# A change to a kernel

A Trainium2 kernel in raw Bass. Each change is traced through the code before it is run; then its result is given, and at the end why.

## The inputs

From the reference program:

~~~python
kernel_name = 'mk_lm_tower_d1_tok_ids256_r4_776bfb'
~~~

The reference program's inputs, by name, type and shape:

~~~text
x: int32 [2, 2048]
L0_tok_token_W: float32 [128, 64]
L0_tok_pe: float32 [128, 64]
L0_attn_ln1_g: float32 [64]
L0_attn_ln1_b: float32 [64]
L0_attn_qkv_w: float32 [64, 192]
L0_attn_qkv_b: float32 [192]
L0_attn_bias_table: float32 [1023]
L0_attn_scale: float32 []
L0_attn_proj_w: float32 [64, 64]
L0_attn_proj_b: float32 [64]
L0_attn_ln2_g: float32 [64]
L0_attn_ln2_b: float32 [64]
L0_ffn_Wg: float32 [64, 8]
L0_ffn_bg: float32 [8]
L0_ffn_bias: float32 [8]
L0_ffn_W1: float32 [8, 64, 128]
L0_ffn_b1: float32 [8, 128]
L0_ffn_W2: float32 [8, 128, 64]
L0_ffn_b2: float32 [8, 64]
~~~

## The kernel

This version passes the check below. Parts that the changes do not touch are left out, as marked.

~~~python
from contextlib import ExitStack
import concourse.bass as bass
from concourse import mybir
F32 = mybir.dt.float32
F16 = mybir.dt.float16
BF16 = mybir.dt.bfloat16
I32 = mybir.dt.int32
U32 = mybir.dt.uint32
ALU = mybir.AluOpType
ACT = mybir.ActivationFunctionType
AX = mybir.AxisListType
P = 128
VOCAB = 128
D = 64
SEQS, LEN = 2, 2048
ROWS = LEN // P
TABLE = 1023
FIRST = LEN // 2
SEP_ID, PAD_ID = 13, 1
# ... lines 20 to 25 stand in the diff
HSCALE = 32.0
YSCALE = HSCALE * XSCALE
TOE = 1408
TOE_FLAT = TOE - 1024
NQ = 4
HALF = NQ * P
JBLK = FIRST // P
FIRST_BLOCK = (0, 2, 6, 10, 14)
SIZE = (2, 4, 4, 4, 4)
# ... lines 35 to 41 stand in the diff
IDS = 257
W1W = EXPERTS * HID + EXPERTS
C_G2, C_B2, C_PB, C_GB, C_SC = 3 * D, 4 * D, 5 * D, 6 * D, 6 * D + 2 * EXPERTS
VECS = C_SC + 1
C_PROJ, C_G1, C_B1 = 3 * D, 4 * D, 4 * D + 1
QW = 4 * D + 2
def build(nc, x, token_w, vecs, qkv, bias_table, w1g, w2b1, b2, out):
    ids_dram = nc.dram_tensor("ids_scratch", (SEQS, LEN), BF16, kind="Internal").ap()
    with ExitStack() as ctx:
        def sb(name, shape, dt=F32):
            return ctx.enter_context(nc.sbuf_tensor(name, shape, dt))
        def sem(name):
            return ctx.enter_context(nc.semaphore(name))
        bank = [ctx.enter_context(nc.psum_tensor(f"bank{i}", [P, 512], F32)) for i in range(8)]
        iota_row = sb("iota_row", [P, P])
        iota_h = sb("iota_h", [P, P], F16)
        iota_p = sb("iota_p", [P, 1])
        ident = sb("ident", [P, P])
        ident_h = sb("ident_h", [P, P], F16)
# ... lines 61 to 66 stand in the diff
        is_sep = sb("is_sep", [ROWS, P])
# ... lines 68 to 86 stand in the diff
        qkv_sb = sb("qkv_sb", [D + 1, QW])
        gb_sum = sb("gb_sum", [P, EXPERTS])
# ... lines 89 to 95 left out
        b2_row = sb("b2_row", [1, EXPERTS * D])
        b2_rest = sb("b2_rest", [1, EXPERTS * D])
        b2_part = sb("b2_part", [1, 3, EXPERTS * D], BF16)
        b2_k = sb("b2_k", [3, EXPERTS * D], BF16)
# ... lines 100 to 102 left out
        vy = sb("vy", [P, 3, D])
        vstat = sb("vstat", [P, 3, 6])
        vmv = sb("vmv", [P, 3, 2])
        vvar = sb("vvar", [P, 3])
        vrs = sb("vrs", [P, 3])
        hvT = sb("hvT", [D + 1, IDS])
        qT = sb("qT", [D, IDS])
        kT = sb("kT", [D, IDS])
        vT = sb("vT", [D, IDS])
        vp = sb("vp", [P, 3, D + 1])
# ... lines 113 to 115 left out
        vh_skip = sb("vh_skip", [1, D + 1])
        v_sel = sb("v_sel", [8, 8, D + 1])
        cnt_late = sb("cnt_late", [P, SEQS])
# ... lines 119 to 127 stand in the diff
        eg = sb("eg", [P, GW])
        eg_hi = sb("eg_hi", [P, GW], F16)
# ... lines 130 to 133 left out
        sk_a = sb("sk_a", [P, 8])
        sk_p = sb("sk_p", [P, 8])
# ... lines 136 to 143 left out
        on = sb("on", [P, MAXB, D])
# ... lines 145 to 168 left out
        fin_part = sb("fin_part", [P, 3, 3, D], BF16)
        looked = sb("looked", [P, SEQS, 8, D])
# ... lines 171 to 177 stand in the diff
        s_ident = sem("s_ident")
        s_ids = sem("s_ids")
# ... lines 180 to 195 stand in the diff
        s_hl = sem("s_hl")
        s_hT = sem("s_hT")
        s_hTsb = sem("s_hTsb")
        s_qkv = sem("s_qkv")
        s_qsb = sem("s_qsb")
        s_ksb = sem("s_ksb")
        s_vproj = sem("s_vproj")
        s_vp = sem("s_vp")
# ... lines 204 to 212 left out
        s_b2p = sem("s_b2p")
        s_m = sem("s_m")
        s_a = sem("s_a")
        s_asb = sem("s_asb")
        s_p = sem("s_p")
        s_sk = sem("s_sk")
        s_skp = sem("s_skp")
# ... lines 220 to 232 left out
        s_lgread = sem("s_lgread")
# ... lines 234 to 275 left out
            def link(self, ins):
                self.n += 1
                ins.then_inc(self.s, 1)
                self.eng.wait_ge(self.s, self.n)
        block = ctx.enter_context(nc.Block())
# ... lines 281 to 294 stand in the diff
            sp.wait_ge(s_b2p, 1)
            sp.dma_start(b2_k[:], b2_part[:]).then_inc(loads["b2_k"], 16)
            stores = 0
            def store(dst, src):
                sp.dma_start(dst, src).then_inc(s_out, 16)
# ... lines 300 to 302 left out
            for u in range(1, UNITS):
                sp.wait_ge(s_fin, u + 1)
# ... lines 305 to 312 left out
                if u == 3:
                    for s in range(SEQS):
                        sp.wait_ge(s_looked, s + 1)
                        store(out[s, 0:FIRST, :].rearrange("(n p) d -> p n d", p=P), looked[:, s, :, :])
                    sp.wait_ge(s_looked, 3)
                    store(out[1, FIRST:FIRST + 1, :], looked1[:])
                    stores += 3
            sp.wait_ge(s_out, 16 * stores)
        @block.gpsimd
        def _(pool):
# ... lines 323 to 326 left out
            pool.iota(iota_p[:], [[0, 1]], base=0, channel_multiplier=1,
                      allow_small_or_imprecise_dtypes=True).then_inc(s_const, 1)
# ... lines 329 to 343 stand in the diff
                link(pool.tensor_copy(dst(1), left))
                link(pool.tensor_tensor(left, left, dst(1), ALU.subtract))
# ... lines 346 to 351 stand in the diff
                pool.wait_ge(loads["w2"], 16)
                pool.tensor_scalar(b1_col[:], w2_sb[:, EXPERTS * D:], HSCALE, 0.0, ALU.mult, ALU.add)
                pool.wait_ge(loads["w1"], 16)
                link(pool.tensor_scalar(w1_sb[:], w1_sb[:], XSCALE, 0.0, ALU.mult, ALU.add))
                link(pool.tensor_copy(w1_hi[:], w1_sb[:]))
                pool.tensor_tensor(w1_lo[:], w1_sb[:], w1_hi[:], ALU.subtract).then_inc(s_w1s, 1)
            def table_values():
                pool.wait_ge(s_vp, 2)
# ... lines 360 to 366 stand in the diff
                pool.wait_ge(loads["w2"], 16)
                w2 = w2_sb[:, 0:EXPERTS * D]
# ... lines 369 to 374 stand in the diff
            def rsqrt2(g):
                pool.wait_ge(s_var2, g + 1)
                pool.tensor_tensor(rs2[:, 0:SIZE[g]], var2[:, 0:SIZE[g]], neghalf[:, 0:SIZE[g]], ALU.pow).then_inc(s_rs2, 1)
            def fin_parts(step):
                src = fin_all[:, 0:3, :]
# ... lines 380 to 387 left out
                    link(pool.tensor_tensor(rest3, rest3, fin_part[:, 1], ALU.subtract))
                else:
# ... lines 390 to 396 stand in the diff
            rsqrt2(3); low(2, 5); low(2, 6); low(2, 7); fin_parts(0); fin_parts(1); fin_parts(2)
            fin_parts(3); rsqrt1(4); low(3, 0); low(3, 1); fin_parts(4); rsqrt2(4); low(3, 2); low(3, 3)
            low(3, 4); low(3, 5); low(3, 6); low(3, 7); low(4, 0); low(4, 1); low(4, 2); low(4, 4)
# ... lines 400 to 415 stand in the diff
                act.wait_ge(s_onet, s + 1)
                act.activation(oneh_junk[:, FIRST * s:FIRST * (s + 1) + s], oneh_t[:, LEN * s + FIRST:LEN * (s + 1) + s],
                               ACT.Copy, accum_out=cnt_late[:, s:s + 1]).then_inc(s_cntlate, 1)
            def read_v():
                act.wait_ge(s_qkv, 3)
                act.copy(vT[:], bank[5][0:D, 0:IDS]).then_inc(s_qsb, 1)
            def pair_exps():
                act.wait_ge(s_gmax, 1)
                for n, (a, b) in enumerate(((S0, S1), (S1, SK), (SK, GW))):
                    act.activation(eg[:, a:b], bank[6][:, a:b], ACT.Exp, bias=gmax[:, n:n + 1]).then_inc(s_eg, 1)
            def read_turned_exps():
                act.wait_ge(s_egT, 1)
                act.copy(egT[:, 0:2, :], bank[3][:, 0:2 * P].rearrange("p (s d) -> p s d", d=P))
                act.copy(egT[0:1, 2, :], bank[3][0:1, 2 * P:3 * P]).then_inc(s_egTsb, 1)
            def squares(g):
                act.wait_ge(s_u, g + 1)
                if g >= 1:
                    act.wait_ge(s_var1, g)
                act.activation(usq[:, 0:SIZE[g], :], bank[3][:, 0:SIZE[g] * (D + 1)].rearrange("p (b d) -> p b d", d=D + 1),
                               ACT.Square).then_inc(s_usq, 1)
            def score_tile(t):
                act.wait_ge(s_a, t + 1)
                if t >= 2:
                    act.wait_ge(s_p, t - 1)
                act.copy(a_sb[:, t % 2, :], bank[A_BANK[t]][:, :]).then_inc(s_asb, 1)
            def read_turned(g):
                act.wait_ge(s_xT, g + 1)
                if g >= 2:
                    act.wait_ge(s_z, EXPERTS * (g - 1))
                act.copy(xT[:, g % 2, 0:P * SIZE[g]], bank5h[:, 0:P * SIZE[g]]).then_inc(s_xTsb, 1)
            def hidden(k, e):
# ... lines 447 to 460 left out
            def choice_exp(g):
                act.wait_ge(s_gd, g + 1)
                act.activation(ge[:, 0:SIZE[g]], gd[:, 0:SIZE[g]], ACT.Exp).then_inc(s_ge, 1)
            def read_look(n):
                act.wait_ge(s_look, n + 1)
                if n < 2:
# ... lines 467 to 473 stand in the diff
            hidden(1, 1); hidden(1, 2); hidden(1, 3); hidden(1, 4); hidden(1, 5); squares(3)
            read_turned(2); hidden(1, 6); hidden(1, 7); hidden(2, 0); hidden(2, 1); choice_exp(2)
            hidden(2, 2); score_tile(3); hidden(2, 3); hidden(2, 4); hidden(2, 5); hidden(2, 6)
            hidden(2, 7); read_turned(3); squares(4); hidden(3, 0); hidden(3, 1); hidden(3, 2)
# ... lines 478 to 482 left out
        def _(dve):
# ... lines 484 to 486 left out
            dve.wait_ge(s_const, 1)
            dve.tensor_scalar(ident_b[:], iota_row[:], iota_p[:, 0:1], None, ALU.is_equal)
            dve.tensor_copy(iota_h[:], iota_row[:])
            dve.tensor_scalar(pmask[:], iota_p[:], 1.0, None, ALU.min).then_inc(s_ident, 1)
            dve.tensor_scalar(ident[:], iota_row[:], iota_p[:, 0:1], None, ALU.is_equal)
            dve.tensor_scalar(ident_h[:], iota_row[:], iota_p[:, 0:1], None, ALU.is_equal).then_inc(s_ident, 1)
            dve.wait_ge(loads["ids"], 16)
            link(dve.tensor_copy(ids_f[:], ids_i[:]))
            dve.tensor_scalar(is_sep[:], ids_f[:, 0, :], float(SEP_ID), float(SKIP_ID - PAD_ID), ALU.is_equal, ALU.mult)
            link(dve.tensor_scalar(is_pad[:], ids_f[:, 1, :], float(PAD_ID), None, ALU.is_equal))
# ... lines 497 to 505 stand in the diff
            def row_stats(src, stats, means, var, n, mul, add, signal):
# ... lines 507 to 512 left out
                dve.tensor_scalar(var[:], means[:, :, 1], mul, add, ALU.mult, ALU.add).then_inc(signal, 1)
            def centre(dst, src, means, n):
# ... lines 515 to 562 stand in the diff
            def read_counts():
                dve.wait_ge(s_cnt, 1)
# ... lines 565 to 580 stand in the diff
            def skip_columns():
# ... lines 582 to 590 stand in the diff
                    ins = dve.tensor_reduce(gmax[:, n:n + 1], bank[6][:, a:b], AX.X, ALU.max)
                link(ins)
# ... lines 593 to 599 stand in the diff
                link(dve.tensor_reduce(vsum[:], vp[:, :, 0:D], AX.X, ALU.add))
                link(dve.tensor_scalar(vmean[:], vsum[:], 1.0 / D, None, ALU.mult))
                dve.tensor_tensor(vp[:, :, 0:D], vp[:, :, 0:D], vmean[:].unsqueeze(2).to_broadcast([P, 3, D]),
                                  ALU.subtract).then_inc(s_vp, 1)
            def split_exps():
# ... lines 605 to 618 stand in the diff
                dve.wait_ge(s_asb, t + 1)
                dve.scalar_tensor_tensor(pT[:, t, :], bank[M_BANK[t]][:, :], flat_w[:, s, half:half + 1],
                                         a_sb[:, t % 2, :], ALU.add, ALU.mult).then_inc(s_p, 1)
# ... lines 622 to 626 left out
            def rows_a(g):
                m = SIZE[g]
                dve.wait_ge(s_usq, g + 1)
                dve.tensor_scalar(deps[:, 0:m], usq[:, 0:m, D], EPS, None, ALU.mult)
                link(dve.tensor_reduce(uss[:, 0:m], usq[:, 0:m, 0:D], AX.X, ALU.add))
                dve.scalar_tensor_tensor(var1[:, 0:m], uss[:, 0:m], 1.0 / D, deps[:, 0:m], ALU.mult, ALU.add).then_inc(s_var1, 1)
            def rows_b(g):
                m, u, h, hg = parts_of(g)
                dve.wait_ge(s_rs1, g + 1)
                link(rescale(on[:, 0:m], u[:, :, 0:D], rs1[:, 0:m], m))
                link(dve.tensor_tensor(og[:, 0:m], on[:, 0:m], bcast(vec[:, C_G2:C_G2 + D], [P, m, D], 1), ALU.mult))
                dve.tensor_tensor(hg, og[:, 0:m], h, ALU.add).then_inc(s_h2, 1)
            def rows_b2(g):
                m, u, h, hg = parts_of(g)
                dve.wait_ge(s_h2, g + 1)
                row_stats(hg, stat, mv[:, 0:m], var2[:, 0:m], m, 1.0 / (XSCALE * XSCALE), EPS / (XSCALE * XSCALE), s_var2)
                link(centre(xc[:, 0:m], hg, mv[:, 0:m], m))
# ... lines 644 to 678 left out
            def weigh(n):
                u, i = unit_of(n)
                dve.wait_ge(s_y, n + 1)
                dve.tensor_tensor(prod[:, n % 2], bank[Y_BANK[n % 2]][:, :].rearrange("p (e d) -> p e d", d=D),
                                  comb[:, u % 2, i, :].unsqueeze(2).to_broadcast([P, EXPERTS, D]),
                                  ALU.mult).then_inc(s_prod, 1)
            def gather(n):
# ... lines 686 to 688 left out
                if i == SIZE[u] - 1:
                    bs = slice(FIRST_BLOCK[u], n + 1)
# ... lines 691 to 702 stand in the diff
            def low(k, e):
                n = EXPERTS * k + e
                dve.wait_ge(s_hid, n + 1)
                if k >= 2:
# ... lines 707 to 715 stand in the diff
            rows_b2(3); weigh(2); gather(2); weigh(3); choose_b(2); gather(3); weigh(4); key_part(3)
            gather(4); weigh(5); rows_c(3); gather(5); rows_a(4); choose_a(3); weigh(6); gather(6)
            rows_b(4); rows_b2(4); weigh(7); gather(7); rows_c(4); weigh(8); gather(8); weigh(9)
# ... lines 719 to 722 left out
        def _(pe_):
            mm = pe_.matmul
            pe_.wait_ge(s_ident, 1)
            pe_.wait_ge(s_ids, 1)
            for s in range(SEQS):
# ... lines 728 to 767 stand in the diff
                                 start=(j == 0 and part == 0), stop=(j == js - 1 and part == 1))
                if j1 >= js:
                    ins.then_inc(s_m, 1)
            def scores(t):
                s, half = tile_s(t)
                if t == 0:
                    pe_.wait_ge(s_egs, 1)
                    pe_.wait_ge(s_skrow, 1)
# ... lines 776 to 782 stand in the diff
                ins = mm(dst, eg_lo[:, P * s:P * s + P], oneh_t[:, q0:q0 + HALF], start=False, stop=(s == 0))
                if s:
# ... lines 785 to 800 stand in the diff
                for i in range(2 * NQ):
# ... lines 802 to 809 left out
            def skip_turn():
                pe_.wait_ge(s_skp, 1)
                pe_.transpose(bank[1][0:8, 0:P], sk_p[:], ident[:]).then_inc(s_skT, 1)
# ... lines 813 to 826 left out
            def attended(b, i):
# ... lines 828 to 839 left out
                if s:
# ... lines 841 to 852 stand in the diff
                for s in range(SEQS):
                    pe_.transpose(bank[3][:, P * s:P * s + P], eg[:, P * s:P * s + P], ident[:])
                pe_.transpose(bank[3][0:1, 2 * P:3 * P], eg[:, SK - 1:SK], ident[:]).then_inc(s_egT, 1)
            def embed(g):
# ... lines 857 to 863 stand in the diff
                    embedded(FIRST_BLOCK[g] + i, i)
            def attend(b, n):
# ... lines 866 to 870 left out
                if i + n == SIZE[g]:
# ... lines 872 to 883 stand in the diff
                ins.then_inc(s_xT, 1)
            def gate(g):
# ... lines 886 to 891 left out
            def first_layer(k, e):
# ... lines 893 to 898 left out
                if n < 2:
                    pe_.wait_ge(*((s_idcol, 1), (s_skTsb, 1))[n])
# ... lines 901 to 938 left out
            def look_up(n):
                if n == 0:
                    pe_.wait_ge(s_fpart, 1)
                    pe_.wait_ge(s_lgread, UNITS)
                else:
                    pe_.wait_ge(s_looked, n)
                if n < 2:
                    for i in range(FIRST // P):
                        ins = look(bank[5][:, D * i:D * i + D], n, LEN * n + P * i, P, P * i)
# ... lines 948 to 960 stand in the diff
            first_layer(2, 2); second_layer(2); second_layer(3); first_layer(2, 3); first_layer(2, 4)
# ... lines 962 to 970 left out
def kernel(**inputs):
# ... lines 972 to 976 left out
    table = a["attn_bias_table"]
    w1 = a["ffn_W1"].transpose(1, 0, 2).reshape(D, -1)
    w1 = _np.concatenate([w1, a["ffn_Wg"]], 1)
# ... lines 980 to 1003 left out
~~~

## The check

Each version is built for the chip and then run in the instruction-level simulator with its race detector on. The run must end, and the outputs must be finite and agree with the reference within bounds. A version can fail by a data race, a semaphore race, a deadlock, NaN or inf, wrong values, a read of memory that it has not written, or a refusal by the build. The simulator fills memory that was never written with NaN and refuses most reads of bytes that still belong to an earlier tile. The race detector takes semaphore waits and drains, with what follows from them, as order. Queue order serves between TensorE's matmuls and transposes, except in the row-tile case below; on another engine it does not order a compute instruction's write after an earlier compute instruction's read, whatever the distance. It also counts as data races, when nothing orders them, two engines on one PSUM bank and 32-partition quadrant, reads included; two matmuls from different row tiles of one tiling mode into one bank and quadrant; and two Pool instructions in which different Q7 cores both read or both write the same 16 partitions, the cores being counted from each operand's start partition. A wait on an engine's compute instruction covers its earlier compute instructions. Most reads of SBUF or PSUM bytes last written under another tensor's name are refused, padding included.

## Change 1, to the kernel above

~~~diff
--- before.py
+++ after.py
@@ -20,6 +20,7 @@
 SKIP_ID = 128
 EXPERTS, HID = 8, 128
 EPS = 1e-5
+LN_ESCALE = 15 * 0.6931471805599453
 ABSENT = -1e30
 ESCALE = 32768.0
 XSCALE = 64.0
@@ -35,7 +36,6 @@
 UNITS = len(SIZE)
 BLOCKS = sum(SIZE)
 MAXB = max(SIZE)
-BY_POOL = 3
 HSLOTS = 6
 S0, S1, SK = 0, 128, 257
 GW = 386
@@ -61,6 +61,7 @@
         ident_b = sb("ident_b", [P, P], BF16)
         ones_h = sb("ones_h", [P, 1], F16)
         ones_b = sb("ones_b", [P, P], BF16)
+        ones_f = sb("ones_f", [1, P])
         neghalf = sb("neghalf", [P, 8])
         ids_i = sb("ids_i", [ROWS, SEQS, P], I32)
         ids_f = sb("ids_f", [ROWS, SEQS, P])
@@ -68,19 +69,22 @@
         is_pad = sb("is_pad", [ROWS, P])
         ids_b = sb("ids_b", [ROWS, SEQS, P], BF16)
         id_col = sb("id_col", [P, SEQS * ROWS])
+        id_colh = sb("id_colh", [P, SEQS * ROWS], F16)
         oneh_j = sb("oneh_j", [P, SEQS * JBLK, P], F16)
         skip_j = sb("skip_j", [P, ROWS], F16)
         ids_all = sb("ids_all", [P, SEQS * LEN + 1], BF16)
         oneh_t = sb("oneh_t", [P, SEQS * LEN + 1], F16)
         oneh_junk = sb("oneh_junk", [P, LEN + 1], F16)
         skip_row = sb("skip_row", [1, LEN + 1], F16)
-        table_all = sb("table_all", [P, TABLE])
+        table_part = sb("table_part", [P, 8])
         hankel = sb("hankel", [P, 1024])
-        tmax = sb("tmax", [P, 2])
+        efull = sb("efull", [P, 1024])
+        tmax = sb("tmax", [P, 1])
+        ntop = sb("ntop", [1, 1])
         nbmax = sb("nbmax", [P, 1])
         toe_hi = sb("toe_hi", [P, TOE], F16)
         toe_lo = sb("toe_lo", [P, TOE], F16)
-        flat = sb("flat", [P, 1])
+        flat = efull[:, 0:1]
         w_tok = sb("w_tok", [P, D])
         vec = sb("vec", [P, VECS])
         hv = vec[:, 0:3 * D].rearrange("p (s d) -> p s d", d=D)
@@ -119,9 +123,10 @@
         cnt = sb("cnt", [P, SEQS, 2])
         cnt_half = sb("cnt_half", [P, SEQS, 3])
         skc = sb("skc", [P, ROWS])
-        sk_half = sb("sk_half", [P, 3])
+        sk_suf = sb("sk_suf", [P, ROWS])
         flat_w = sb("flat_w", [P, SEQS, 2])
-        sk_flat = sb("sk_flat", [P, 2])
+        sk_flat = sb("sk_flat", [P, JBLK])
+        sk_w = sb("sk_w", [P, JBLK])
         absent = sb("absent", [P, 3])
         absent_d = sb("absent_d", [P, IDS], BF16)
         gmax = sb("gmax", [P, 3])
@@ -171,7 +176,8 @@
         looked1 = sb("looked1", [1, D])
         rest = sb("rest", [P, 3 * D])
         loads = {n: sem("ld_" + n) for n in (
-            "ids", "table", "hankel", "scratch", "ids_all", "w_tok", "vecs", "qkv", "w1", "w2", "b2", "b2_k")}
+            "ids", "table", "hankel", "scratch", "ids_late", "ids_early", "w_tok", "hv", "vecs", "qkv", "w1", "w2",
+            "b2", "b2_k")}
         s_const = sem("s_const")
         s_dve = sem("s_dve")
         s_pool = sem("s_pool")
@@ -180,16 +186,20 @@
         s_idT = sem("s_idT")
         s_idcol = sem("s_idcol")
         s_onej = sem("s_onej")
-        s_onejp = sem("s_onejp")
         s_cnt = sem("s_cnt")
         s_cntread = sem("s_cntread")
         s_cntlate = sem("s_cntlate")
         s_absent = sem("s_absent")
         s_onet = sem("s_onet")
         s_skrow = sem("s_skrow")
+        s_tmax = sem("s_tmax")
+        s_tmaxT = sem("s_tmaxT")
+        s_ntop = sem("s_ntop")
+        s_ntops = sem("s_ntops")
         s_nbmax = sem("s_nbmax")
         s_expb = sem("s_expb")
         s_toe = sem("s_toe")
+        s_flat = sem("s_flat")
         s_hv = sem("s_hv")
         s_vvar = sem("s_vvar")
         s_vrs = sem("s_vrs")
@@ -281,14 +291,14 @@
         @block.sync
         def _(sp):
             sp.dma_start(ids_i[:], x.rearrange("s (r p) -> r s p", p=P)).then_inc(loads["ids"], 16)
-            sp.dma_start(vec[:], vecs.partition_broadcast(P)).then_inc(loads["vecs"], 16)
-            sp.dma_start(table_all[:], bias_table[0:TABLE].partition_broadcast(P)).then_inc(loads["table"], 16)
+            sp.dma_start(table_part[:], bias_table[0:1024].rearrange("(p c) -> p c", c=8)).then_inc(loads["table"], 16)
+            sp.dma_start(hankel[:], bass.AP(bias_table.tensor, 0, [[1, P], [1, 1024]])).then_inc(loads["hankel"], 16)
             sp.wait_ge(s_ids, 1)
             sp.dma_start(ids_dram.rearrange("s (r p) -> r s p", p=P), ids_b[:]).then_inc(loads["scratch"], 16)
-            sp.dma_start(hankel[:], bass.AP(bias_table.tensor, 0, [[1, P], [1, 1024]])).then_inc(loads["hankel"], 16)
             sp.wait_ge(loads["scratch"], 16)
-            sp.dma_start(ids_all[:, 0:SEQS * LEN],
-                         ids_dram.rearrange("s n -> (s n)").partition_broadcast(P)).then_inc(loads["ids_all"], 16)
+            ids_by_seq = ids_all[:, 0:SEQS * LEN].rearrange("p (s n) -> p s n", n=LEN)
+            sp.dma_start(ids_by_seq[:, :, FIRST:], ids_dram[:, FIRST:].partition_broadcast(P)).then_inc(loads["ids_late"], 16)
+            sp.dma_start(ids_by_seq[:, :, 0:FIRST], ids_dram[:, 0:FIRST].partition_broadcast(P)).then_inc(loads["ids_early"], 16)
             sp.dma_start(w1_sb[:], w1g).then_inc(loads["w1"], 16)
             sp.dma_start(b2_row[:], b2).then_inc(loads["b2"], 16)
             sp.dma_start(w2_sb[:], w2b1).then_inc(loads["w2"], 16)
@@ -329,15 +339,15 @@
             pool.memset(neghalf[:], -0.5)
             pool.memset(vp[:], 1.0)
             pool.memset(ones_h[:], 1.0)
+            pool.memset(ones_f[:], 1.0)
             pool.memset(ones_b[:], 1.0).then_inc(s_const, 1)
             pool.wait_ge(s_const, 2)
-            for n in range(2):
-                pool.wait_ge(s_vvar, n + 1)
-                pool.tensor_tensor(vrs[:], vvar[:], neghalf[:, 0:3], ALU.pow).then_inc(s_vrs, 1)
-            pool.wait_ge(s_idcol, 1)
-            pool.wait_ge(s_ident, 1)
-            for c in range(BY_POOL):
-                pool.tensor_scalar(oneh_j[:, c, :], iota_h[:], id_col[:, c:c + 1], 0.0, ALU.is_equal, ALU.add).then_inc(s_onejp, 1)
+            pool.wait_ge(s_vvar, 1)
+            pool.tensor_tensor(vrs[:], vvar[:], neghalf[:, 0:3], ALU.pow).then_inc(s_vrs, 1)
+            pool.wait_ge(s_expb, 1)
+            pool.tensor_copy(toe_hi[:, 0:TOE_FLAT], toe_hi[:, TOE_FLAT:TOE_FLAT + 1].to_broadcast([P, TOE_FLAT]))
+            pool.wait_ge(s_toe, 1)
+            pool.tensor_copy(toe_lo[:, 0:TOE_FLAT], toe_lo[:, TOE_FLAT:TOE_FLAT + 1].to_broadcast([P, TOE_FLAT])).then_inc(s_flat, 1)
             def parts(src, dst, left):
                 link(pool.tensor_copy(dst(0), src))
                 link(pool.tensor_tensor(left, src, dst(0), ALU.subtract))
@@ -346,6 +356,7 @@
                 return pool.tensor_copy(dst(2), left)
             rest3 = rest[:].rearrange("p (s d) -> p s d", d=D)
             pool.wait_ge(s_hv, 1)
+            pool.wait_ge(loads["vecs"], 16)
             link(pool.tensor_tensor(hb[:], hv, bcast(vec[:, C_B2:C_B2 + D], [P, 3, D], 1), ALU.add))
             parts(hb[:], lambda i: h_part[:, i], rest3).then_inc(s_hb, 1)
             def w1_parts():
@@ -360,7 +371,7 @@
                 pool.wait_ge(s_absent, 1)
                 for s in range(SEQS):
                     pool.tensor_scalar(vh[:, s, :], vp[:, s, :], cnt_half[:, s, 2:3], 0.0, ALU.mult, ALU.add)
-                link(pool.tensor_scalar(vh_skip[:], vp[0:1, 2, :], sk_half[0:1, 2:3], 0.0, ALU.mult, ALU.add))
+                link(pool.tensor_scalar(vh_skip[:], vp[0:1, 2, :], sk_suf[0:1, 0:1], 0.0, ALU.mult, ALU.add))
                 pool.tensor_tensor(v_sel[:], ident[0:8, 0:8].unsqueeze(2).to_broadcast([8, 8, D + 1]),
                                    bcast(vp[0:8, 2, :], [8, 8, D + 1], 1), ALU.mult).then_inc(s_vh, 1)
             def w2_parts():
@@ -369,6 +380,14 @@
                 link(pool.tensor_scalar(w2, w2, XSCALE, 0.0, ALU.mult, ALU.add))
                 link(pool.tensor_copy(w2_hi[:], w2))
                 pool.tensor_tensor(w2_lo[:], w2, w2_hi[:], ALU.subtract).then_inc(s_w2s, 1)
+            def bias_parts():
+                pool.wait_ge(loads["b2"], 16)
+                link(pool.tensor_scalar(b2_row[:], b2_row[:], YSCALE, 0.0, ALU.mult, ALU.add))
+                link(pool.tensor_copy(b2_part[:, 0], b2_row[:]))
+                link(pool.tensor_tensor(b2_rest[:], b2_row[:], b2_part[:, 0], ALU.subtract))
+                link(pool.tensor_copy(b2_part[:, 1], b2_rest[:]))
+                link(pool.tensor_tensor(b2_rest[:], b2_rest[:], b2_part[:, 1], ALU.subtract))
+                pool.tensor_copy(b2_part[:, 2], b2_rest[:]).then_inc(s_b2p, 1)
             def rsqrt1(g):
                 pool.wait_ge(s_var1, g + 1)
                 pool.tensor_tensor(rs1[:, 0:SIZE[g]], var1[:, 0:SIZE[g]], neghalf[:, 0:SIZE[g]], ALU.pow).then_inc(s_rs1, 1)
@@ -390,7 +409,7 @@
                     pool.tensor_copy(fin_part[:, 2], rest3).then_inc(s_fpart, 1)
             def low(k, e):
                 low_part(pool, k, e).then_inc(s_lo_p, 1)
-            w1_parts(); table_values(); rsqrt1(0); rsqrt2(0); w2_parts(); rsqrt1(1); low(0, 0)
+            w1_parts(); table_values(); bias_parts(); rsqrt1(0); rsqrt2(0); w2_parts(); rsqrt1(1); low(0, 0)
             low(0, 1); low(0, 2); rsqrt2(1); low(0, 3); low(0, 4); low(0, 5); rsqrt1(2); low(0, 6)
             low(0, 7); low(1, 0); low(1, 1); rsqrt2(2); low(1, 2); low(1, 3); low(1, 4); low(1, 5)
             rsqrt1(3); low(1, 6); low(1, 7); low(2, 0); low(2, 1); low(2, 2); low(2, 3); low(2, 4)
@@ -400,16 +419,24 @@
             low(4, 6); low(4, 7)
         @block.scalar
         def _(act):
+            act.dma_start(vec[:, 0:3 * D], vecs[0:3 * D].partition_broadcast(P)).then_inc(loads["hv"], 16)
             act.dma_start(w_tok[:], token_w).then_inc(loads["w_tok"], 16)
             act.dma_start(qkv_sb[:], qkv).then_inc(loads["qkv"], 16)
+            act.dma_start(vec[:, 3 * D:], vecs[3 * D:].partition_broadcast(P)).then_inc(loads["vecs"], 16)
             act.preload_act_table(ACT.Exp)
+            def table_exps(part):
+                cols = slice(HALF * part, HALF * (part + 1))
+                src = hankel[:, HALF * (1 - part):HALF * (2 - part)][:, ::-1]
+                act.activation(toe_hi[:, TOE_FLAT + HALF * part:TOE_FLAT + HALF * (part + 1)], src, ACT.Exp, bias=nbmax[:, 0:1])
+                act.activation(efull[:, cols], src, ACT.Exp, bias=nbmax[:, 0:1]).then_inc(s_expb, 1)
+            act.wait_ge(loads["hankel"], 16)
+            act.wait_ge(s_nbmax, 1)
+            table_exps(0)
             act.wait_ge(s_hT, 1)
             act.wait_ge(loads["qkv"], 16)
             act.activation(hvT[0:D, :], bank[2][0:D, 0:IDS], ACT.Identity, bias=qkv_sb[0:D, C_B1:C_B1 + 1],
                            scale=qkv_sb[0:D, C_G1:C_G1 + 1]).then_inc(s_hTsb, 1)
-            act.wait_ge(loads["hankel"], 16)
-            act.wait_ge(s_nbmax, 1)
-            act.activation(hankel[:], hankel[:], ACT.Exp, bias=nbmax[:, 0:1]).then_inc(s_expb, 1)
+            table_exps(1)
             act.wait_ge(s_qkv, 1)
             act.copy(qT[:], bank[3][0:D, 0:IDS]).then_inc(s_qsb, 1)
             def count_late(s):
@@ -467,7 +494,7 @@
                     act.copy(looked[:, n, :, :], bank[5][:, :].rearrange("p (n d) -> p n d", d=D)).then_inc(s_looked, 1)
                 else:
                     act.copy(looked1[:], bank[5][0:1, 0:D]).then_inc(s_looked, 1)
-            count_late(0); count_late(1); read_v(); pair_exps(); read_turned_exps(); squares(0)
+            read_v(); count_late(0); count_late(1); pair_exps(); read_turned_exps(); squares(0)
             score_tile(0); read_turned(0); choice_exp(0); squares(1); hidden(0, 0); hidden(0, 1)
             hidden(0, 2); hidden(0, 3); score_tile(1); hidden(0, 4); hidden(0, 5); squares(2)
             read_turned(1); hidden(0, 6); hidden(0, 7); choice_exp(1); score_tile(2); hidden(1, 0)
@@ -497,9 +524,11 @@
             link(dve.tensor_tensor(is_pad[:], is_pad[:], is_sep[:], ALU.mult))
             dve.tensor_copy(ids_b[:, 0, :], ids_f[:, 0, :])
             dve.tensor_tensor(ids_b[:, 1, :], ids_f[:, 1, :], is_pad[:], ALU.add).then_inc(s_ids, 1)
+            dve.wait_ge(loads["table"], 16)
+            dve.tensor_reduce(tmax[:], table_part[:], AX.X, ALU.max).then_inc(s_tmax, 1)
             dve.wait_ge(s_ident, 1)
             dve.wait_ge(loads["w_tok"], 16)
-            dve.wait_ge(loads["vecs"], 16)
+            dve.wait_ge(loads["hv"], 16)
             dve.scalar_tensor_tensor(hv[:, 0, :], w_tok[:], pmask[:, 0:1], hv[:, 0, :], ALU.mult, ALU.add)
             dve.scalar_tensor_tensor(hv[:, 1, :], w_tok[:], pmask[:, 0:1], hv[:, 1, :], ALU.mult, ALU.add).then_inc(s_hv, 1)
             dve.wait_ge(s_hv, 1)
@@ -515,48 +544,51 @@
                 return dve.tensor_tensor(dst, src, means[:, :, 0].unsqueeze(2).to_broadcast([P, n, D]), ALU.subtract)
             def rescale(dst, src, rs, n):
                 return dve.tensor_tensor(dst, src, rs[:].unsqueeze(2).to_broadcast([P, n, D]), ALU.mult)
-            row_stats(hv, vstat, vmv, vvar, 3, 1.0, EPS, s_vvar)
-            link(centre(vy[:], hv, vmv, 3))
+            for i in range(3):
+                ins = dve.bn_stats(vstat[:, i, :], hv[:, i, :])
+            dve.wait_ge(s_tmaxT, 1)
+            dve.tensor_reduce(ntop[:], bank[1][0:1, 0:P], AX.X, ALU.max, negate=True).then_inc(s_ntop, 1)
+            link(ins)
+            for i in range(3):
+                ins = dve.bn_aggr(vmv[:, i, :], vstat[:, i, :])
+            link(ins)
+            dve.tensor_scalar(vvar[:], vmv[:, :, 1], 1.0 + EPS, EPS * EPS, ALU.mult, ALU.add).then_inc(s_vvar, 1)
+            dve.wait_ge(s_ntops, 1)
+            dve.tensor_scalar(nbmax[:], bank[1][:, P:P + 1], LN_ESCALE, None, ALU.add).then_inc(s_nbmax, 1)
             dve.wait_ge(s_idT, 1)
             dve.tensor_copy(id_col[:], bank[0].bitcast(BF16)[:, 0:2 * ROWS]).then_inc(s_idcol, 1)
             dve.wait_ge(s_idcol, 1)
-            dve.wait_ge(loads["table"], 16)
-            dve.tensor_reduce(tmax[:, 0:1], table_all[:, 0:512], AX.X, ALU.max)
-            dve.wait_ge(s_vrs, 1)
-            link(rescale(vy[:], vy[:], vrs, 3))
-            row_stats(vy, vstat, vmv, vvar, 3, 1.0, EPS, s_vvar)
-            link(centre(vy[:], vy[:], vmv, 3))
-            link(dve.tensor_reduce(tmax[:, 1:2], table_all[:, 512:TABLE], AX.X, ALU.max))
-            dve.wait_ge(s_vrs, 2)
-            rescale(vy[:], vy[:], vrs, 3).then_inc(s_hl, 1)
-            link(dve.tensor_reduce(nbmax[:], tmax[:], AX.X, ALU.max))
-            dve.tensor_scalar(nbmax[:], nbmax[:], -1.0, None, ALU.mult).then_inc(s_nbmax, 1)
-            dve.tensor_scalar(skip_j[:], id_col[:, ROWS:2 * ROWS], float(SKIP_ID), None, ALU.is_equal)
-            def one_hot_rows():
-                for c in range(BY_POOL, SEQS * JBLK):
+            def one_hot_rows(c0, c1):
+                for c in range(c0, c1):
                     col = c // JBLK * ROWS + c % JBLK
                     ins = dve.tensor_scalar(oneh_j[:, c, :], iota_h[:], id_col[:, col:col + 1], None, ALU.is_equal)
                 ins.then_inc(s_onej, 1)
+            def spread_values():
+                dve.wait_ge(s_vrs, 1)
+                for i in range(3):
+                    ins = dve.tensor_scalar(vy[:, i, :], hv[:, i, :], vmv[:, i, 0:1], vrs[:, i:i + 1], ALU.subtract, ALU.mult)
+                ins.then_inc(s_hl, 1)
+            def skip_blocks():
+                dve.tensor_scalar(skip_j[:], id_col[:, ROWS:2 * ROWS], float(SKIP_ID), None, ALU.is_equal).then_inc(s_onej, 1)
             def one_hot_cols(a, b):
                 return dve.tensor_scalar(oneh_t[:, a:b], ids_all[:, a:b], iota_p[:, 0:1], None, ALU.is_equal)
             def late_one_hots():
-                dve.wait_ge(loads["ids_all"], 16)
+                dve.wait_ge(loads["ids_late"], 16)
                 link(dve.tensor_copy(ids_all[:, SEQS * LEN:], ids_all[:, LEN + FIRST:LEN + FIRST + 1]))
                 link(dve.memset(ids_all[:, LEN + FIRST:LEN + FIRST + 1], float(SKIP_ID)))
                 for s in range(SEQS):
                     one_hot_cols(LEN * s + FIRST, LEN * (s + 1) + s).then_inc(s_onet, 1)
             def early_one_hots():
+                dve.wait_ge(loads["ids_early"], 16)
                 for s in range(SEQS):
                     one_hot_cols(LEN * s, LEN * s + FIRST)
+                dve.wait_ge(loads["vecs"], 16)
                 link(dve.tensor_tensor(gb_sum[:], vec[:, C_GB:C_GB + EXPERTS], vec[:, C_GB + EXPERTS:C_SC], ALU.add))
-            def toeplitz():
-                dve.wait_ge(s_expb, 1)
-                link(dve.tensor_scalar(toe_hi[:, TOE_FLAT:TOE], hankel[:, ::-1], ESCALE, None, ALU.mult))
-                link(dve.scalar_tensor_tensor(toe_lo[:, TOE_FLAT:TOE], hankel[:, ::-1], ESCALE, toe_hi[:, TOE_FLAT:TOE],
-                                              ALU.mult, ALU.subtract))
-            def toeplitz_flat():
-                dve.tensor_copy(toe_hi[:, 0:TOE_FLAT], toe_hi[:, TOE_FLAT:TOE_FLAT + 1].to_broadcast([P, TOE_FLAT]))
-                dve.tensor_copy(toe_lo[:, 0:TOE_FLAT], toe_lo[:, TOE_FLAT:TOE_FLAT + 1].to_broadcast([P, TOE_FLAT])).then_inc(s_toe, 1)
+            def toeplitz_low(part):
+                cols = slice(TOE_FLAT + HALF * part, TOE_FLAT + HALF * (part + 1))
+                dve.wait_ge(s_expb, part + 1)
+                dve.tensor_tensor(toe_lo[:, cols], efull[:, HALF * part:HALF * (part + 1)], toe_hi[:, cols],
+                                  ALU.subtract).then_inc(s_toe, 1)
             def read_k():
                 dve.wait_ge(s_qkv, 2)
                 dve.tensor_copy(kT[:], bank[4][0:D, 0:IDS]).then_inc(s_ksb, 1)
@@ -565,16 +597,15 @@
                 dve.tensor_copy(cnt[:].rearrange("p s c -> p (s c)"), bank[1][:, 0:4])
                 dve.tensor_copy(skc[:], bank[1][:, 8:8 + ROWS]).then_inc(s_cntread, 1)
                 dve.wait_ge(s_cntread, 1)
-                dve.tensor_reduce(sk_half[:, 0:1], skc[:, NQ:ROWS], AX.X, ALU.add)
-                dve.tensor_reduce(sk_half[:, 1:2], skc[:, 2 * NQ:ROWS], AX.X, ALU.add)
-                dve.tensor_reduce(sk_half[:, 2:3], skc[:], AX.X, ALU.add)
+                link(dve.tensor_tensor_scan(sk_suf[:, ::-1], skc[:, ::-1], skc[:, ::-1], 0.0, ALU.add, ALU.bypass))
+                dve.tensor_scalar(sk_flat[:], sk_suf[:, 1:1 + JBLK], flat, None, ALU.mult)
             def penalties():
                 dve.wait_ge(s_cntlate, SEQS)
                 dve.tensor_copy(cnt_half[:, :, 1], cnt_late[:])
                 link(dve.tensor_tensor(cnt_half[:, :, 0], cnt[:, :, 1], cnt_late[:], ALU.add))
                 link(dve.tensor_tensor(cnt_half[:, :, 2], cnt[:, :, 0], cnt_half[:, :, 0], ALU.add))
                 dve.tensor_scalar(absent[:, 0:2], cnt_half[:, :, 2], 0.0, ABSENT, ALU.is_equal, ALU.mult)
-                link(dve.tensor_scalar(absent[:, 2:3], sk_half[:, 2:3], 0.0, ABSENT, ALU.is_equal, ALU.mult))
+                link(dve.tensor_scalar(absent[:, 2:3], sk_suf[:, 0:1], 0.0, ABSENT, ALU.is_equal, ALU.mult))
                 dve.tensor_scalar(absent_d[:, 0:P], ident[:], absent[:, 0:1], None, ALU.mult)
                 dve.tensor_scalar(absent_d[:, P:2 * P], ident[:], absent[:, 1:2], None, ALU.mult)
                 dve.tensor_scalar(absent_d[:, 2 * P:2 * P + 1], ident[:, 0:1], absent[:, 2:3], None, ALU.mult).then_inc(s_absent, 1)
@@ -582,9 +613,7 @@
                 dve.tensor_scalar(skip_row[:], ids_all[0:1, LEN:], float(SKIP_ID), None, ALU.is_equal).then_inc(s_skrow, 1)
             def flat_weights():
                 dve.wait_ge(s_toe, 1)
-                link(dve.tensor_tensor(flat[:], toe_hi[:, 0:1], toe_lo[:, 0:1], ALU.add))
-                dve.tensor_scalar(flat_w[:], cnt_half[:, :, 0:2], flat[:, 0:1], None, ALU.mult)
-                dve.tensor_scalar(sk_flat[:], sk_half[:, 0:2], flat[:, 0:1], None, ALU.mult)
+                dve.tensor_scalar(flat_w[:], cnt_half[:, :, 0:2], flat, None, ALU.mult)
             def row_maxima():
                 dve.wait_ge(s_g, 1)
                 for n, (a, b) in enumerate(((S0, S1), (S1, SK), (SK, GW))):
@@ -593,7 +622,8 @@
                 dve.tensor_scalar(gmax[:], gmax[:], -1.0, None, ALU.mult).then_inc(s_gmax, 1)
             def values():
                 dve.wait_ge(s_vproj, 1)
-                dve.scalar_tensor_tensor(vp[:, :, 0:D], bank[2][:, 0:3 * D].rearrange("p (s d) -> p s d", d=D),
+                dve.wait_ge(loads["vecs"], 16)
+                dve.scalar_tensor_tensor(vp[:, :, 0:D], bank[4][:, 0:3 * D].rearrange("p (s d) -> p s d", d=D),
                                          vec[:, C_SC:C_SC + 1], bcast(vec[:, C_PB:C_PB + D], [P, 3, D], 1),
                                          ALU.mult, ALU.add).then_inc(s_vp, 1)
                 dve.wait_ge(s_vp, 1)
@@ -605,14 +635,6 @@
                 dve.wait_ge(s_eg, 3)
                 link(dve.tensor_scalar(eg_hi[:], eg[:], ESCALE, None, ALU.mult))
                 dve.scalar_tensor_tensor(eg_lo[:], eg[:], ESCALE, eg_hi[:], ALU.mult, ALU.subtract).then_inc(s_egs, 1)
-            def bias_parts():
-                dve.wait_ge(loads["b2"], 16)
-                link(dve.tensor_scalar(b2_row[:], b2_row[:], YSCALE, None, ALU.mult))
-                link(dve.tensor_copy(b2_part[:, 0], b2_row[:]))
-                link(dve.tensor_tensor(b2_rest[:], b2_row[:], b2_part[:, 0], ALU.subtract))
-                link(dve.tensor_copy(b2_part[:, 1], b2_rest[:]))
-                link(dve.tensor_tensor(b2_rest[:], b2_rest[:], b2_part[:, 1], ALU.subtract))
-                dve.tensor_copy(b2_part[:, 2], b2_rest[:]).then_inc(s_b2p, 1)
             def key_part(t):
                 s, half = tile_s(t)
                 dve.wait_ge(s_m, t + 1)
@@ -691,12 +713,9 @@
                     dve.tensor_tensor(fin_all[:, bs, :], acc[:, 0:SIZE[u]], h_all[:, bs, :], ALU.add).then_inc(s_fin, 1)
             def skip_key():
                 dve.wait_ge(s_sk, 1)
-                link(dve.tensor_copy(sk_a[:], bank[1][:, 8:16]))
-                for half in range(2):
-                    q = slice(NQ * half, NQ * half + NQ)
-                    ins = dve.scalar_tensor_tensor(sk_p[:, q], bank[1][:, q], sk_flat[:, half:half + 1], sk_a[:, q],
-                                                   ALU.add, ALU.mult)
-                ins.then_inc(s_skp, 1)
+                dve.tensor_copy(sk_a[:], bank[1][:, 8:16])
+                link(dve.tensor_tensor(sk_w[:], bank[1][:, 0:JBLK], sk_flat[:], ALU.add))
+                dve.tensor_tensor(sk_p[:], sk_w[:], sk_a[:], ALU.mult).then_inc(s_skp, 1)
             def skip_key_rows():
                 dve.wait_ge(s_skT, 1)
                 dve.tensor_copy(sk_pT[:], bank[1][0:8, 0:P]).then_inc(s_skTsb, 1)
@@ -707,9 +726,10 @@
                     dve.wait_ge(s_y, FIRST_BLOCK[k - 1])
                 link(dve.tensor_copy(hid_hi[:, k % 2, e, 0:P * SIZE[k]], hid[:, n % HSLOTS, 0:P * SIZE[k]]))
                 low_part(dve, k, e).then_inc(s_lo_d, 1)
-            one_hot_rows(); late_one_hots(); toeplitz(); toeplitz_flat(); read_k(); read_counts()
-            penalties(); early_one_hots(); values(); flat_weights(); row_maxima(); skip_columns()
-            bias_parts(); split_exps(); rows_a(0); rows_b(0); rows_b2(0); skip_key(); rows_c(0)
+            one_hot_rows(JBLK, JBLK + NQ); spread_values(); one_hot_rows(JBLK + NQ, 2 * JBLK); toeplitz_low(0)
+            one_hot_rows(0, JBLK); skip_blocks(); toeplitz_low(1); read_k(); late_one_hots(); read_counts()
+            values(); skip_columns(); penalties(); flat_weights(); row_maxima(); early_one_hots()
+            split_exps(); rows_a(0); rows_b(0); rows_b2(0); skip_key(); rows_c(0)
             key_part(0); skip_key_rows(); choose_a(0); choose_b(0); rows_a(1); rows_b(1); rows_b2(1)
             key_part(1); rows_c(1); rows_a(2); choose_a(1); rows_b(2); rows_b2(2); weigh(0); key_part(2)
             gather(0); rows_c(2); weigh(1); choose_b(1); rows_a(3); choose_a(2); gather(1); rows_b(3)
@@ -728,40 +748,52 @@
                 ins = pe_.transpose(bank[0].bitcast(BF16)[:, ROWS * s:ROWS * s + ROWS], ids_b[:, s, :],
                                     ident_b[0:ROWS, 0:ROWS])
             ins.then_inc(s_idT, 1)
+            pe_.wait_ge(s_ident, 2)
+            pe_.wait_ge(s_tmax, 1)
+            pe_.transpose(bank[1][0:1, 0:P], tmax[:], ident[:]).then_inc(s_tmaxT, 1)
+            pe_.wait_ge(s_const, 2)
+            pe_.wait_ge(s_ntop, 1)
+            mm(bank[1][:, P:P + 1], ones_f[:], ntop[:], start=True, stop=True).then_inc(s_ntops, 1)
             pe_.wait_ge(s_hl, 1)
-            pe_.wait_ge(s_ident, 2)
             for i in range(2):
                 pe_.transpose(bank[2][0:D, P * i:P * i + P], vy[:, i, :], ident[:])
             pe_.transpose(bank[2][0:D, 2 * P:IDS], vy[0:1, 2, :], ident[0:1, 0:1]).then_inc(s_hT, 1)
             pe_.wait_ge(s_hTsb, 1)
             for i in range(3):
                 mm(bank[3 + i][0:D, 0:IDS], qkv_sb[:, D * i:D * i + D], hvT[:], start=True, stop=True).then_inc(s_qkv, 1)
-            pe_.wait_ge(s_onej, 1)
-            pe_.wait_ge(s_onejp, BY_POOL)
-            pe_.wait_ge(s_const, 2)
-            for s in range(SEQS):
-                for c in range(2):
-                    for j in range(NQ):
-                        mm(bank[1][:, 2 * s + c:2 * s + c + 1], oneh_j[:, JBLK * s + NQ * c + j, :], ones_h[:],
-                           start=(j == 0), stop=(j == NQ - 1))
-            mm(bank[1][:, 8:8 + ROWS], ones_b[:], skip_j[:], start=True, stop=True).then_inc(s_cnt, 1)
+            def counts():
+                pe_.wait_ge(s_onej, 4)
+                pe_.wait_ge(s_nbmax, 1)
+                for s in range(SEQS):
+                    for c in range(2):
+                        for j in range(NQ):
+                            mm(bank[1][:, 2 * s + c:2 * s + c + 1], oneh_j[:, JBLK * s + NQ * c + j, :], ones_h[:],
+                               start=(j == 0), stop=(j == NQ - 1))
+                mm(bank[1][:, 8:8 + ROWS], ones_b[:], skip_j[:], start=True, stop=True).then_inc(s_cnt, 1)
             def of_slot(x, i):
                 return x[:, P * i:P * i + P] if i < 2 else x[:, 2 * P:IDS].to_broadcast([D, P])
             def project_values():
                 pe_.wait_ge(s_qsb, 2)
+                pe_.wait_ge(s_ksb, 1)
                 for i in range(3):
-                    ins = mm(bank[2][:, D * i:D * i + D], of_slot(vT, i), qkv_sb[0:D, C_PROJ:C_PROJ + D], start=True, stop=True)
+                    ins = mm(bank[4][:, D * i:D * i + D], of_slot(vT, i), qkv_sb[0:D, C_PROJ:C_PROJ + D], start=True, stop=True)
                 ins.then_inc(s_vproj, 1)
             def weights(t, j0=0, j1=2 * NQ):
                 s, half = tile_s(t)
                 if t == 0 and j0 == 0:
                     pe_.wait_ge(s_toe, 1)
+                    pe_.wait_ge(s_onej, 1)
                 if t == 1 and j0 == 0:
-                    pe_.wait_ge(s_vp, 1)
+                    pe_.wait_ge(s_toe, 2)
+                    pe_.wait_ge(s_onej, 2)
+                    pe_.wait_ge(s_hTsb, 1)
                 if t >= 2 and j0 == 0:
+                    pe_.wait_ge(s_onej, 3)
                     pe_.wait_ge(s_p, t)
                 js = (NQ, 2 * NQ)[half]
                 for j in range(j0, min(j1, js)):
+                    if t == 0 and j == 1:
+                        pe_.wait_ge(s_flat, 1)
                     z = TOE_FLAT + HALF * half - P * j
                     for part, toe in enumerate((toe_hi, toe_lo)):
                         ins = mm(bank[M_BANK[t]][:, :], oneh_j[:, JBLK * s + j, :], toe[:, z:z + HALF],
@@ -776,7 +808,8 @@
                     pe_.wait_ge(s_qsb, 2)
                 if t >= 1:
                     pe_.wait_ge(s_asb, t)
-                    pe_.wait_ge(s_lgread, t)
+                if t >= 2:
+                    pe_.wait_ge(s_lgread, t - 1)
                 q0 = LEN * s + FIRST + HALF * half
                 dst = bank[A_BANK[t]][:, :]
                 mm(dst, eg_hi[:, P * s:P * s + P], oneh_t[:, q0:q0 + HALF], start=True, stop=False)
@@ -785,16 +818,14 @@
                     for part, e in enumerate((eg_hi, eg_lo)):
                         ins = mm(dst, e[0:1, SK:SK + P], skip_row[:, q0 - LEN:q0 - LEN + HALF], start=False, stop=part == 1)
                 ins.then_inc(s_a, 1)
-            def skip_weights(i0, i1):
-                pe_.wait_ge(s_toe, 1)
+            def skip_weights():
+                pe_.wait_ge(s_toe, 2)
                 pe_.wait_ge(s_cntread, 1)
-                for i in range(i0, i1):
-                    js = NQ * (i // NQ + 1)
-                    for j in range(js):
-                        z = TOE_FLAT + P * (i - j)
-                        for part, toe in enumerate((toe_hi, toe_lo)):
-                            mm(bank[1][:, i:i + 1], toe[:, z:z + P], skip_j[:, j:j + 1],
-                               start=(j == 0 and part == 0), stop=(j == js - 1 and part == 1))
+                for d in range(JBLK):
+                    z = TOE_FLAT + P * d
+                    for part, toe in enumerate((toe_hi, toe_lo)):
+                        mm(bank[1][:, d:JBLK], toe[:, z:z + P], skip_j[:, 0:JBLK - d], start=(d == 0 and part == 0),
+                           stop=(d == JBLK - 1 and part == 1), skip_group_check=True)
             def skip_scores():
                 pe_.wait_ge(s_egs, 1)
                 pe_.wait_ge(s_skrow, 1)
@@ -841,12 +872,16 @@
                     pe_.wait_ge(s_skTsb, 1)
                     ins = mm(u, sk_pT[:], v_sel[:, r, :], start=False, stop=True)
                 return ins
+            pairs = ((S0, S1, 0), (S1, SK, P), (SK, GW, P))
             def pair_scores():
                 pe_.wait_ge(s_ksb, 1)
+                pe_.wait_ge(s_qsb, 1)
+                for i, (a, b, k0) in enumerate(pairs):
+                    mm(bank[6][:, a:b], of_slot(qT, i), kT[:, k0:k0 + b - a], start=(i == 0), stop=False, skip_group_check=True)
+            def pair_penalties():
                 pe_.wait_ge(s_absent, 1)
-                for i, (a, b, k0) in enumerate(((S0, S1, 0), (S1, SK, P), (SK, GW, P))):
-                    mm(bank[6][:, a:b], of_slot(qT, i), kT[:, k0:k0 + b - a], start=True, stop=False)
-                    ins = mm(bank[6][:, a:b], ones_b[:], absent_d[:, k0:k0 + b - a], start=False, stop=True)
+                for a, b, k0 in pairs:
+                    ins = mm(bank[6][:, a:b], ones_b[:], absent_d[:, k0:k0 + b - a], start=False, stop=True, skip_group_check=True)
                 ins.then_inc(s_g, 1)
             def turn_exps():
                 pe_.wait_ge(s_eg, 3)
@@ -857,7 +892,7 @@
                 if g == 0:
                     pe_.wait_ge(s_hb, 1)
                     pe_.wait_ge(s_skrow, 1)
-                    pe_.wait_ge(s_ksb, 1)
+                    pe_.wait_ge(s_vp, 1)
                 else:
                     pe_.wait_ge(s_h2, g)
                 for i in range(SIZE[g]):
@@ -872,12 +907,9 @@
                     ins.then_inc(s_u, 1)
             def turn(g):
                 pe_.wait_ge(s_xs, g + 1)
-                if g == 0:
-                    pe_.wait_ge(s_asb, 1)
-                else:
+                pe_.wait_ge(s_asb, min(g + 2, NQ))
+                if g:
                     pe_.wait_ge(s_lgread, g)
-                    if g < NQ:
-                        pe_.wait_ge(s_asb, g + 1)
                 for b in range(SIZE[g]):
                     ins = pe_.transpose(bank5h[:, P * b:P * b + P], xs[:, g % 2, b, :, :].rearrange("p a d -> p (a d)"),
                                         ident_h[:])
@@ -948,13 +980,13 @@
                 else:
                     ins = look(bank[5][0:1, 0:D], 1, SEQS * LEN, 1, LEN)
                 ins.then_inc(s_look, 1)
-            project_values(); skip_weights(0, 4); pair_scores(); weights(0, 0, 4); turn_exps()
-            weights(1, 0, 2); embed(0); weights(1, 2, 4); attend(0, 2); skip_weights(4, 8)
-            skip_scores(); weights(1, 4, 6); scores(0); embed(1); skip_turn(); turn(0); gate(0)
-            attend(2, 4); first_layer(0, 0); first_layer(0, 1); scores(1); first_layer(0, 2)
-            first_layer(0, 3); weights(1, 6, 8); first_layer(0, 4); embed(2); first_layer(0, 5)
-            attend(6, 4); first_layer(0, 6); turn(1); weights(2, 0, 2); gate(1); first_layer(0, 7)
-            scores(2); first_layer(1, 0); first_layer(1, 1); second_layer(0); first_layer(1, 2)
+            weights(0, 0, 4); counts(); pair_scores(); project_values(); weights(1, 0, 4); skip_weights()
+            weights(1, 4, 8); pair_penalties(); embed(0); turn_exps(); attend(0, 2); skip_scores(); scores(0)
+            scores(1); embed(1); skip_turn(); attend(2, 4); weights(2, 0, 2); turn(0); gate(0)
+            first_layer(0, 0); first_layer(0, 1); embed(2); first_layer(0, 2)
+            attend(6, 4); first_layer(0, 3); first_layer(0, 4); first_layer(0, 5)
+            scores(2); first_layer(0, 6); turn(1); gate(1); first_layer(0, 7)
+            first_layer(1, 0); first_layer(1, 1); second_layer(0); first_layer(1, 2)
             weights(2, 2, 4); first_layer(1, 3); second_layer(1); first_layer(1, 4); first_layer(1, 5)
             embed(3); attend(10, 4); first_layer(1, 6); turn(2); first_layer(1, 7); gate(2)
             weights(3, 0, 2); first_layer(2, 0); scores(3); weights(3, 2, 4); first_layer(2, 1)
~~~

### Trace

**Step 1, the diff in order.**
- Constants: `LN_ESCALE` in, `BY_POOL` out.
- Buffers: `ones_f`, `id_colh`, `table_part`, `efull`, `ntop`, `sk_suf`, `sk_w` in. `flat` becomes `efull[:, 0:1]`, `tmax` shrinks, `sk_flat` widens to 8.
- Semaphores: `ids_all` load splits into `ids_late` and `ids_early`; `vecs` splits off `hv`. `s_tmax`, `s_tmaxT`, `s_ntop`, `s_ntops`, `s_flat` are added and `s_onejp` is removed.
- sync queue: the table loads as [128, 8], hankel moves earlier, ids_all arrives in two DMAs.
- gpsimd: one `vrs` power, flat copies into `toe_hi`/`toe_lo`, `bias_parts` arrives from Vector.
- scalar: vecs DMAs, `table_exps(0)` and `(1)`, `read_v` moved first.
- vector: maximum over bank 1, merged double normalisation, split one-hots, `toeplitz_low`, suffix scan, `values` reads bank 4, calls reordered.
- tensor: maximum transpose and broadcast in bank 1, `counts`, `project_values` into bank 4, diagonal `skip_weights`, split pair scores, new order.

**Step 2, the bank 1 hand-offs.** Does Vector ever read bank 1 while TensorE writes it? The transpose to `bank[1][0:1, 0:P]` increments `s_tmaxT`. Vector waits for it, reduces, and increments `s_ntop`. TensorE waits `s_ntop` before writing column 128 and increments `s_ntops`. Vector reads that column for `nbmax` and increments `s_nbmax`, which `counts` waits for. `skip_weights` then waits `s_cntread`, after both count copies. Every hand-off has its wait.

**Step 3, the late `link(ins)`.** The last `bn_stats` gets its increment after `ntop`'s reduce is issued. `s_dve` is raised only through `link`, one at a time, so the count stays n. The wait stands before `bn_aggr`, where the data is needed. The merged variance is v(1+e)+e², which equals (v+e)·(v/(v+e)+e), the product of the two normalisations. The numbers hold.

**Step 4, the exponent table.** For part 0 the source is `hankel[:, 512:1024]` reversed, into `toe_hi` columns 384 to 895. Part 1 takes `hankel[:, 0:512]` reversed into 896 to 1407. Column 384+k thus holds hankel column 1023−k, as the old full reversal did. The bias is −max + 15 ln 2, so the largest value is about 32768 and fits fp16. `toeplitz_low(part)` waits `s_expb` part+1, and the same wait covers the earlier `toe_hi` activation. Pool's flat copy waits `s_expb` 1 and then `s_toe` 1. TensorE's tile 0 reads z=384 at j=0 and waits `s_flat` before j=1, z=256. Tile 1 waits `s_toe` 2 for z=896. These reads are ordered.

**Step 5, one-hot counts.** `s_onej` rises to 1 after c=8..11, 2 after 12..15, 3 after 0..7, 4 after `skip_j`. `counts` waits 4. Tiles 0 and 1 wait 1 and 2, which is right if `tile_s` gives sequence 1 first; that function is left out, so this is not settled here.

**Step 6, a cycle of waits?** ACT's `table_exps(0)` needs `s_nbmax`, which depends on the table load, Vector and two TensorE instructions, none behind ACT. `spread_values` needs Pool's `vrs`, whose only data wait is `s_vvar`. TensorE then gets `s_hl`, ACT gets `s_hT`, and `table_exps(1)` releases `toeplitz_low(1)`. `read_k` waits `s_qkv` 2, issued before `weights(0)`. `weights(0)` needs `s_flat`, which Pool gives after `s_toe` 1. `counts`, `pair_scores` and `project_values` find their producers earlier on the other queues. No cycle appears in this part.

**Step 7, banks 4 and 6.** `project_values` waits `s_ksb` 1 before overwriting bank 4, which `read_k` has then left. Only the first pair-score matmul starts bank 6. It clears the bank's bits, so the other two write disjoint columns by overwriting, and the penalties add, as the Trainium skill's page "PSUM — Partial Sum Buffer" describes. The groups do not clear one another.

**Step 8, the diagonal skip weights.** At d=0 columns 0..7 take `skip_j[:, 0:8]`; at d=3 columns 3..7 take `skip_j[:, 0:5]`; at d=7 column 7 takes `skip_j[:, 0:1]`. Column i sums j from 0 to i. `sk_suf[:, i+1]` supplies the remaining j, times `flat`. The total matches the former half-based sum, where j>i reached only flat columns. The values agree.

**Step 9, who waits for the early ids?** The loads are now
`sp.dma_start(ids_by_seq[:, :, FIRST:], …).then_inc(loads["ids_late"], 16)` and
`sp.dma_start(ids_by_seq[:, :, 0:FIRST], …).then_inc(loads["ids_early"], 16)`.
The first writes columns 1024..2047 and 3072..4095. The second writes 0..1023 and 2048..3071. On Vector, `late_one_hots` waits only `ids_late`; its own operands run 1024..2047 and 3072..4096, all late, so it is covered. `early_one_hots` waits `ids_early` before columns 0..1023 and 2048..3071, also covered.

**Step 10, the third reader.** `skip_columns` consists of the single line
`dve.tensor_scalar(skip_row[:], ids_all[0:1, LEN:], float(SKIP_ID), …)`.
Its operand is partition 0, columns 2048..4096, so 2048..3071 come from the early DMA. Before, the one `ids_all` wait in `late_one_hots` covered all of it. The new order is `late_one_hots(); read_counts(); values(); skip_columns(); penalties(); flat_weights(); row_maxima(); early_one_hots()`. The only wait on `ids_early` follows this read, three functions later.

**Step 11, could something else order it?** Between the two, Vector waits for `s_cnt`, `s_cntread`, `s_vproj`, `vecs` and `s_vp`. `s_cnt` comes from TensorE after `s_onej`, `s_nbmax` and `s_flat`; `s_vproj` after `s_qsb` and `s_ksb`; `vecs` from a DMA issued by ACT. None has `ids_early` in its history. Being on the same sync queue behind or beside `ids_late` does not help: the Trainium skill's page "DMA: Bandwidth & Descriptors" states that two DMAs through one engine are not ordered and that only the full completion semaphore orders a reader. Here the early DMA is even issued after the late one. The write of columns 2048..3071 on partition 0 and Vector's read are therefore unordered.

**Step 12, would it matter in values?** `scores` uses `skip_row[:, q0 - LEN:…]` with q0−LEN ≥ 1024, the late part. Stale early columns would probably not spoil the result. The detector goes by access, not by use, and the read stands. Vector also works through wide one-hots and several TensorE waits before it, so the DMA has probably landed by then, which makes a read of unwritten bytes less likely than the race report.

**Step 13, remaining places.** `bias_parts` on Pool stays on partition 0 and is linked; `vec`'s readers outside the `hv` columns come after a wait for `vecs`. `sk_w` is linked before `sk_p`.

**Step 14, weighing.** The forecast is a data race between the `ids_early` DMA and the `skip_row` read in `skip_columns`, present on every schedule since no wait chain joins them. A never-written read would be the alternative if that DMA came late; the unseen `tile_s` is only a possible further fault.

Verdict before the run: it fails with a data race (chance of passing: 5 in 100).

### Result

The version failed with a data race.

~~~text
RaceCondition: Single-core race (core 0)
READ(ids_all) without proper synchronization with prior op WRITE(ids_all) that updates ld_ids_early to 16, but this READ only waited on ld_ids_early >= 0. The prior op is SDMA packets on HWDGE queue of SP (qSPDynamicHW) engines 0,1,2,3,4,5,6,7,8,9,10,11,12,13,14,15 (#5 on engine 0).
Prior Instruction I-59 :  SP DMACopy out=[dt.bfloat16@ids_all_set:[[4097, 128], [2048, 2], [1, 1024]]] in=[dt.bfloat16@ids_scratch_set:[[0, 128], [2048, 2], [1, 1024]]] queue=qSPDynamicHW mode=Copy oob_is_err=True cce_op=AluOpType.bypass single_packet=False ant_dge_precooked=True  update:S[ld_ids_early]+=16
Current Instruction I-625 : DVE TensorScalarPtr out=[dt.float16@skip_row_set:[[2049, 1], [1, 2049]]] in=[dt.bfloat16@ids_all_set+2048:[[4097, 1], [1, 2049]], 128] op0=AluOpType.is_equal reverse0=False op1=AluOpType.bypass reverse1=False apply_transpose=False is_tensor_scalar_addr=False is_scalar_tensor_tensor=False is_tensor_tensor_scan=False negate_second_output=False  update:S[s_skrow]++1
~~~

## Trying a fix

Step 10 found this race: I-625, `skip_columns`' read from column 2048, waited for `ld_ids_early` >= 0, not the 16 of I-59. Hidden behind it is a deadlock: `turn(2)` waits for `s_asb` 4, but `scores(3)` follows it; `turn(0)` and `weights(2, 0, 2)` also stand in wait cycles.

~~~diff
--- before.py
+++ after.py
@@ -611,4 +611,5 @@
                 dve.tensor_scalar(absent_d[:, 2 * P:2 * P + 1], ident[:, 0:1], absent[:, 2:3], None, ALU.mult).then_inc(s_absent, 1)
             def skip_columns():
+                dve.wait_ge(loads["ids_early"], 16)
                 dve.tensor_scalar(skip_row[:], ids_all[0:1, LEN:], float(SKIP_ID), None, ALU.is_equal).then_inc(s_skrow, 1)
             def flat_weights():
@@ -809,6 +810,5 @@
                 if t >= 1:
                     pe_.wait_ge(s_asb, t)
-                if t >= 2:
-                    pe_.wait_ge(s_lgread, t - 1)
+                    pe_.wait_ge(s_lgread, t)
                 q0 = LEN * s + FIRST + HALF * half
                 dst = bank[A_BANK[t]][:, :]
@@ -908,5 +908,5 @@
             def turn(g):
                 pe_.wait_ge(s_xs, g + 1)
-                pe_.wait_ge(s_asb, min(g + 2, NQ))
+                pe_.wait_ge(s_asb, min(g + 1, NQ))
                 if g:
                     pe_.wait_ge(s_lgread, g)
@@ -983,8 +983,8 @@
             weights(0, 0, 4); counts(); pair_scores(); project_values(); weights(1, 0, 4); skip_weights()
             weights(1, 4, 8); pair_penalties(); embed(0); turn_exps(); attend(0, 2); skip_scores(); scores(0)
-            scores(1); embed(1); skip_turn(); attend(2, 4); weights(2, 0, 2); turn(0); gate(0)
-            first_layer(0, 0); first_layer(0, 1); embed(2); first_layer(0, 2)
-            attend(6, 4); first_layer(0, 3); first_layer(0, 4); first_layer(0, 5)
-            scores(2); first_layer(0, 6); turn(1); gate(1); first_layer(0, 7)
+            embed(1); skip_turn(); turn(0); gate(0); attend(2, 4); first_layer(0, 0)
+            first_layer(0, 1); scores(1); first_layer(0, 2); first_layer(0, 3); first_layer(0, 4)
+            embed(2); first_layer(0, 5); attend(6, 4); first_layer(0, 6); turn(1)
+            weights(2, 0, 2); gate(1); first_layer(0, 7); scores(2)
             first_layer(1, 0); first_layer(1, 1); second_layer(0); first_layer(1, 2)
             weights(2, 2, 4); first_layer(1, 3); second_layer(1); first_layer(1, 4); first_layer(1, 5)
~~~

The wait for 16 orders the whole `skip_row` read, and that load needs nothing from Vector after `s_ids`. `scores(1)`, `scores(2)` and `weights(2, 0, 2)` return behind the gates and turns that ACT's unchanged order serves, with the matching `s_asb` and `s_lgread` counts. The early `weights(1)`, the diagonal skip weights and the split pair scores stay. The remaining risk is a bank shared in left-out lines, or the scan's form; the rest looks ordered. Chance of passing: 72 in 100.

The patched version passed the check.

The run confirms a passing version, in the simulator and not on a chip. It isolates no edit: no run showed the deadlock, nor tested one of the edits without the others. "ACT's unchanged order" holds from `score_tile(0)` on; the change moved `read_v()` ahead. The patch cures the race. It gives up the early `scores(1)`, `scores(2)` and `weights(2, 0, 2)`, and Vector's calls from `skip_columns()` on now wait for the early ids too.

## Why change 1 failed

The rule for the race is in the Trainium skill's "DMA: Bandwidth & Descriptors": data has landed only at the full completion count, and the same queue or engine does not order it. Before the change, one load of `ids_all` and one wait in `late_one_hots`, ahead of `skip_columns`, covered the whole row. A chip is exposed too, since Vector can read old bytes; how far outputs would go wrong is not run and depends on left-out readers.

The deadlock, read from the code and shown by no run, has its own rule: an engine's wait must not need an instruction that stands behind it in its own queue, directly or through another engine. Before the change each `turn(g)` with g below 4 asked for a score tile that ACT copies before `read_turned(g)`, and `scores(g + 1)` followed `gate(g)`. Raising the count by one called for each `score_tile(g + 1)` ahead of `read_turned(g)` on ACT, and for `scores(3)` ahead of `turn(2)` on TensorE. Moving `weights(2, 0, 2)` ahead of `gate(0)` called for an earlier `key_part(1)` on Vector. The change made none of these moves.

The trace in hindsight. The forecast was right; steps 10 and 11 decided it, for the true cause of the race.

Step 6 limits its search for cycles to "this part", and no later step takes up `turn`, `scores` and ACT's `score_tile` and `read_turned`. By the printed lines a cycle stands there, which step 14 does not name even as a possible further fault; no run of the change reached it.

Step 10, "three functions later": `early_one_hots` is the fourth call after `skip_columns`. Step 6, "only data wait is `s_vvar`": `pool.wait_ge(s_const, 2)` also precedes it, and `neghalf` is an operand. Step 6 also leaves out that Vector reaches `nbmax` only past its waits for `w_tok` and `hv`, two loads that ACT issues; they stand ahead of `table_exps(0)` on ACT, so no cycle follows.

Step 9, "all late": column 4096 lies in neither DMA; Vector's `tensor_copy` writes it.

Step 12, "would probably not spoil the result", is a guess: it weighed `scores` alone, and other readers may stand in left-out lines. Step 5's doubt over `tile_s` rests on left-out lines too; the patched version's pass shows no fault there in the simulator.

To carry over. When one load is split into several DMAs with separate semaphores, list every reader of the buffer with its full column range and check that each part's wait stands before it. A reader spanning both parts, moved ahead of the second wait, is the case to look for. When calls are reordered on one engine and a wait's count is raised, walk that engine's own order and the other engines' orders against it as well.
